# A change to a kernel

A Trainium2 kernel in Tile. Each change is traced through the code before it is run; then its result is given, and at the end why.

## The inputs

From the reference program:

~~~python
kernel_name = 'mk_gnn_resnorm_d1_gnn_r8_db2771'
_drawn_inputs = setup_inputs
def setup_inputs(seed: int=0):
    np.random.seed(seed)
    _w = jnp.asarray
    def _rec_inputs():
        import jax
        import jax.numpy as jnp
        _gk = jax.random.key(seed)
        x = -0.000202 + 1 * jax.random.normal(jax.random.fold_in(_gk, 1), (6250, 128), jnp.float32)
        _s = jax.random.randint(jax.random.fold_in(_gk, 2), (100000,), 0, 6250, jnp.int32)
        _d = jax.random.randint(jax.random.fold_in(_gk, 3), (100000,), 0, 6250, jnp.int32)
        _loop = jnp.arange(6250, dtype=jnp.int32)
        src = jnp.concatenate([_s, _d, _loop])
        dst = jnp.concatenate([_d, _s, _loop])
        _o = jnp.argsort(dst, stable=True)
        src = src[_o]
        dst = dst[_o]
        edge_attr_128 = -6.47781e-05 + 0.999943 * jax.random.normal(jax.random.fold_in(_gk, 11), (206250, 128), jnp.float32)
        return (x, src, dst, edge_attr_128)
    x, src, dst, edge_attr_128 = _rec_inputs()
    def _L0_gnn_setup():
        import jax, jax.numpy as jnp
        import numpy as np
        N_NODES = 6250
        N_EDGES = 200000
        DIM_H = 128
        N_HEADS = 8
        OUT_DIM = DIM_H // N_HEADS
        key = jax.random.key(seed)
        ks = jax.random.split(key, 7)
        scale = 1.0 / np.sqrt(DIM_H)
        return {'h': jax.random.normal(ks[0], (N_NODES, DIM_H), dtype=jnp.float32), 'edge_attr': jax.random.normal(ks[1], (N_EDGES, DIM_H), dtype=jnp.float32), 'WQ': jax.random.normal(ks[2], (DIM_H, DIM_H), dtype=jnp.float32) * scale, 'WK': jax.random.normal(ks[3], (DIM_H, DIM_H), dtype=jnp.float32) * scale, 'WV': jax.random.normal(ks[4], (DIM_H, DIM_H), dtype=jnp.float32) * scale, 'WE': jax.random.normal(ks[5], (DIM_H, DIM_H), dtype=jnp.float32) * scale, 'edge_index': jax.random.randint(ks[6], (2, N_EDGES), 0, N_NODES, dtype=jnp.int64)}
    _L0_gnn_all = _L0_gnn_setup()
    _L0_gnn_in = {k: v for k, v in _L0_gnn_all.items() if k in ('WQ', 'WK', 'WV', 'WE')}
    del _L0_gnn_all
    return {'x': x, 'src': src, 'dst': dst, 'edge_attr_128': edge_attr_128, 'L0_gnn_WQ': _L0_gnn_in['WQ'], 'L0_gnn_WK': _L0_gnn_in['WK'], 'L0_gnn_WV': _L0_gnn_in['WV'], 'L0_gnn_WE': _L0_gnn_in['WE']}
def setup_inputs(seed=0):
    import zlib
    import numpy as np
    out = dict(_drawn_inputs(seed))
    spreads = {}
    factors = {}
    for name, (base, spread) in spreads.items():
        noise = np.random.default_rng([zlib.crc32(name.encode()), seed]).standard_normal(out[name].shape)
        drawn = base * np.exp(spread * noise) if base else spread * noise
        out[name] = jnp.asarray(drawn.astype(out[name].dtype))
    for name, factor in factors.items():
        out[name] = (out[name] * factor).astype(out[name].dtype)
    return out
~~~

## The kernel

This version passes the check below.

~~~python
from contextlib import ExitStack
import concourse.bass as bass
import concourse.tile as tile
from concourse import mybir
from concourse.bass import ds
from concourse._compat import with_exitstack
F32 = mybir.dt.float32
I32 = mybir.dt.int32
BF16 = mybir.dt.bfloat16
U8 = mybir.dt.uint8
AF = mybir.ActivationFunctionType
ALU = mybir.AluOpType
AX = mybir.AxisListType
P = 128
N, E, D, H, DH = 6250, 206250, 128, 8, 16
NT = (E + P - 1) // P
EPAD = NT * P
B = 4
G = 4
HW = 64
HALF = 16
DRIFT = 24
LEFT, RIGHT = 1, 1
XC = LEFT + N + RIGHT
MW = D + H
CH = 8
GB = 13
XB = 12
LOCK = XB + 6
STEP = 3
GLEAD = 2
OHB = 3
TAIL = 8
NX = 7
LAST = NT - TAIL
QL = N // P
HEAD = 132
NG = (NT + G - 1) // G
AHEAD = 2
EB = 6
SLAG = 2
WT = 8
RC = 16
NJ = (NT + WT - 1) // WT
QW = 42
QP = 3
QROWS = QP * QW
QLOOK = 3
QREG = 16
COL0 = 26
COLP = (11,5)
COLN = 16
COLV = 70
COLL = 8
ROWB = 44
ROWR = 6
ROWN = 16
ROWL = 3
ROWW = 320
RING = 4096
MR = 3 * WT + 2
QR = 5
SUMS = 8
XT_AT = RING + P
NB = (N + P - 1) // P
def cut_batches():
    out, t = [], 0
    while t < NT:
        k = B
        if t >= NT - TAIL:
            k = 2 if NT - t > 3 else 1
        out.append(range(t, t + k))
        t += k
    return out
def column_tiles():
    batches = cut_batches()
    at = (COL0 + k * COLP[0] // COLP[1] for k in range(len(batches)))
    return [batches[b][-1] for b in at if b < len(batches) and batches[b][-1] < NT - TAIL - 4 * B]
def col_runs(v):
    n = len(column_tiles()) * (P - COLV, COLV)[v]
    return -(-n // (COLN * P))
def column_runs(srcT, v):
    import numpy as np
    cols = srcT.reshape(NT, P)[column_tiles()]
    cols = (cols[:, :P - COLV], cols[:, P - COLV:])[v].ravel()
    runs = np.zeros((col_runs(v) * P, COLN), cols.dtype)
    runs.ravel()[:len(cols)] = cols
    return np.ascontiguousarray(runs.reshape(col_runs(v), P, COLN).transpose(1, 0, 2).reshape(P, -1))
def row_tiles():
    batches = cut_batches()
    at = (ROWB + k * P // ROWR for k in range(len(batches)))
    return [batches[b][B - 2] for b in at if b < len(batches) and batches[b][-1] < NT - TAIL - 4 * B]
def row_runs():
    return -(-len(row_tiles()) * P // (ROWN * P))
def row_numbers(srcT):
    import numpy as np
    rows = srcT.reshape(NT, P)[row_tiles()].ravel()
    runs = np.zeros((row_runs() * P, ROWN), rows.dtype)
    runs.ravel()[:len(rows)] = rows
    return np.ascontiguousarray(runs.reshape(row_runs(), P, ROWN).transpose(1, 0, 2).reshape(P, -1))
def pair_of(t):
    return (t // (2 * G), t // G % 2) if t < LAST else (NT, 1)
def pair_start(k):
    return (2 * k * G * N + NT // 2) // NT - DRIFT
def window_start(t):
    k, half = pair_of(t)
    return QL * P + HW if k == NT else pair_start(k) + HALF * half
def q_built(j):
    return min(NB, (j * N // NJ + 3 * P - 1) // P)
@with_exitstack
def edge_attention(ctx: ExitStack, tc: tile.TileContext, x, xT, srcT, srcA, srcV, srcR, dstT, dstB, dst0, bnd, loB, onB, onQ, eaT,
                   wq, wkv, we, out, kv, qtab, qs, relD, relO):
    nc = tc.nc
    cp = ctx.enter_context(tc.tile_pool(name="const", bufs=1))
    xz = cp.tile([P, XC, 2], F32, name="xz")
    xT_sb = xz[:, :, 0]
    C0 = min(NT, HEAD)
    src_sb = [cp.tile([P, C0], I32, name="src0"), cp.tile([P, max(1, NT - C0)], I32, name="src1")]
    nc.sync.dma_start(src_sb[0], srcT[:, :C0])
    wkv_sb = cp.tile([D, 2 * D], F32, name="wkv_sb")
    nc.scalar.dma_start(wkv_sb, wkv)
    wq_sb = cp.tile([D, D], F32, name="wq_sb")
    we_sb = cp.tile([D, D], F32, name="we_sb")
    nc.scalar.dma_start(we_sb, we)
    nc.scalar.dma_start(wq_sb, wq)
    steps5 = cp.tile([MR, WT * HW], BF16, name="steps5")
    steps_q = cp.tile([QR, QROWS], BF16, name="steps_q")
    nc.sync.dma_start(steps_q, onQ)
    nc.sync.dma_start(steps5, onB)
    ones = cp.tile([P, 1], F32, name="ones")
    nc.vector.memset(ones, 1.0)
    iota_f = cp.tile([P, P], F32, name="iota_f")
    shift = cp.tile([P, 3 * P], F32, name="shift")
    ident = cp.tile([P, P], F32, name="ident")
    onehots = [cp.tile([P, 2, B, P], F32, name=f"onehot{i}") for i in range(OHB)]
    cnt_i = cp.tile([1, 1], I32, name="cnt_i")
    batches = cut_batches()
    nbat = len(batches)
    col_batches = [t // B for t in column_tiles()]
    row_batches = [t // B for t in row_tiles()]
    row_at = cp.tile([P, row_runs(), ROWN], I32, name="row_at")
    kv_flat = kv.rearrange("n f -> (n f)")
    col_at = [cp.tile([P, col_runs(v), COLN], I32, name=f"col_at{v}") for v in range(2)]
    def src_col(t):
        return src_sb[0][:, t:t + 1] if t < C0 else src_sb[1][:, t - C0:t - C0 + 1]
    with ExitStack() as fast:
        ip = fast.enter_context(tc.tile_pool(name="init", bufs=1))
        ep = fast.enter_context(tc.tile_pool(name="edges", bufs=EB))
        cuts = [XC * i // NX for i in range(NX + 1)]
        for i, (a, b) in enumerate(zip(cuts, cuts[1:])):
            st = ep.tile([P, CH * P], F32, name="ea")
            nc.sync.dma_start(st[:, :b - a], xT[:, a:b])
            if i % 2:
                nc.vector.tensor_copy(xT_sb[:, a:b], st[:, :b - a])
            else:
                nc.scalar.copy(xT_sb[:, a:b], st[:, :b - a])
        lo_sb = ip.tile([P, 2, 2], I32, name="lo_sb")
        nc.scalar.dma_start(lo_sb, loB.rearrange("(g p) h -> p g h", p=P))
        io_i = ip.tile([P, 3 * P], I32, name="io_i")
        nc.gpsimd.iota(io_i, pattern=[[1, 3 * P]], base=-P, channel_multiplier=-1)
        io2 = ip.tile([P, P], I32, name="io2")
        nc.gpsimd.iota(io2, pattern=[[1, P]], base=0, channel_multiplier=0)
        nc.vector.tensor_scalar(shift[:HW], io_i[:HW], 0, None, op0=ALU.is_equal)
        nc.vector.tensor_scalar(shift[HW:], io_i[HW:], HALF - HW, None, op0=ALU.is_equal)
        nc.vector.tensor_scalar(ident, io_i[:, P:2 * P], 0, None, op0=ALU.is_equal)
        for h in range(2):
            for tl in onehots:
                nc.vector.memset(tl[:, h, :, HW - HW * h:P - HW * h], 0.0)
        nc.vector.tensor_copy(iota_f, io2)
        dB_sb = [ip.tile([P, WT * P], I32, name="dB_sb", bufs=1)]
        nc.scalar.dma_start(dB_sb[0][:min(P, NJ)], dstB[:min(P, NJ)])
        bnd_c = ip.tile([P, (NJ + P - 1) // P], I32, name="bnd_c")
        nc.scalar.dma_start(bnd_c, bnd[1:].rearrange("o (g p) -> p (o g)", p=P))
        starts = ip.tile([1, NJ], I32, name="starts")
        nc.scalar.dma_start(starts, dst0)
        bnd_r = ip.tile([1, NJ], I32, name="bnd_r")
        nc.scalar.dma_start(bnd_r, bnd[:1, :NJ])
        nc.vector.tensor_tensor(starts, starts, bnd_r, op=ALU.min)
        nc.vector.tensor_scalar(starts, starts, QP, None, op0=ALU.mult)
        third = ip.tile([P, 1], I32, name="third")
        nc.gpsimd.iota(third, pattern=[[0, 1]], base=0, channel_multiplier=21846)
        nc.vector.tensor_scalar(third, third, 16, None, op0=ALU.arith_shift_right)
        node = ip.tile([P, 1], F32, name="node")
        nc.vector.tensor_copy(node, third)
        cn = ip.tile([P, 16], F32, name="cn")
        nc.vector.memset(cn, 0.0)
        counts = []
        def count(rows, cl, vals, hi):
            nc.vector.tensor_scalar(cl, vals, 0.0, float(hi), op0=ALU.max, op1=ALU.min)
            nc.vector.tensor_tensor(cl, cl, vals, op=ALU.is_equal)
            nc.vector.tensor_reduce(cn[:rows, len(counts):len(counts) + 1], cl, axis=AX.X, op=ALU.add)
            counts.append(rows)
        def from_window(i):
            a, k = i * P, min(P, NJ - i * P)
            if i == len(dB_sb):
                dB_sb.append(ip.tile([P, WT * P], I32, name="dB_sb", bufs=1))
                nc.sync.dma_start(dB_sb[i][:k], dstB[a:a + k])
            yield
            d = dB_sb[i]
            w = ip.tile([P, 1], F32, name="wq0", bufs=2)
            nc.vector.tensor_tensor(w[:k], d[:k, :1], bnd_c[:k, i:i + 1], op=ALU.min)
            r = ip.tile([P, WT * P], BF16, name="relq", bufs=1)
            nc.vector.tensor_scalar(r[:k], d[:k], w[:k], None, op0=ALU.subtract)
            nc.sync.dma_start(relD[a:a + k, 0], r[:k])
            cl = ep.tile([P, CH * P], F32, name="ea")
            nc.vector.tensor_tensor(cl[:k], r[:k], r[:k], op=ALU.mult)
            r2 = ip.tile([P, WT * P], BF16, name="relq2", bufs=1)
            nc.scalar.copy(r2[:k], cl[:k])
            nc.sync.dma_start(relD[a:a + k, 1], r2[:k])
            yield
            v = ip.tile([P, WT * P], BF16, name="relv", bufs=1)
            nc.vector.tensor_tensor(v[:k], cl[:k], r2[:k], op=ALU.subtract)
            nc.sync.dma_start(relD[a:a + k, 2], v[:k])
            yield
            cl = ep.tile([P, CH * P], F32, name="ea")
            u = ip.tile([P, 2, WT * P], BF16, name="relo", bufs=1)
            nc.vector.tensor_tensor(u[:k, 0].rearrange("p (h e) -> p h e", h=2),
                                    d[:k].rearrange("p (h e) -> p h e", h=2),
                                    lo_sb[:k, i, :, None].to_broadcast([k, 2, WT * P // 2]), op=ALU.subtract)
            nc.sync.dma_start(relO[a:a + k, 0], u[:k, 0])
            nc.vector.tensor_tensor(cl[:k], u[:k, 0], u[:k, 0], op=ALU.mult)
            nc.scalar.copy(u[:k, 1], cl[:k])
            nc.sync.dma_start(relO[a:a + k, 1], u[:k, 1])
            yield
            v = ip.tile([P, WT * P], BF16, name="relv", bufs=1)
            nc.vector.tensor_tensor(v[:k], cl[:k], u[:k, 1], op=ALU.subtract)
            nc.sync.dma_start(relO[a:a + k, 2], v[:k])
            for rel, hi in ((r, QW - 1), (u[:, 0], HW - 1)):
                yield
                cl = ep.tile([P, CH * P], F32, name="ea")
                count(k, cl[:k], rel[:k], hi)
        def late_loads():
            if NT > C0:
                nc.sync.dma_start(src_sb[1], srcT[:, C0:])
        def count_inside():
            nc.vector.tensor_reduce(cn[:, :1], cn, axis=AX.X, op=ALU.add)
            pc = psT.tile([1, 1], F32, name="pc", tag="oT")
            nc.tensor.matmul(pc, cn[:, :1], ones, start=True, stop=True)
            nc.vector.tensor_copy(cnt_i, pc)
        gp = fast.enter_context(tc.tile_pool(name="gather", bufs=GB))
        wp = fast.enter_context(tc.tile_pool(name="work", bufs=3))
        rp = fast.enter_context(tc.tile_pool(name="rows", bufs=2))
        sp = fast.enter_context(tc.tile_pool(name="sums", bufs=7))
        psE = fast.enter_context(tc.tile_pool(name="psE", bufs=1, space=bass.MemoryType.PSUM))
        psQ = fast.enter_context(tc.tile_pool(name="psQ", bufs=1, space=bass.MemoryType.PSUM))
        psT = fast.enter_context(tc.tile_pool(name="psT", bufs=2, space=bass.MemoryType.PSUM))
        psA = fast.enter_context(tc.tile_pool(name="psA", bufs=2, space=bass.MemoryType.PSUM))
        psX = fast.enter_context(tc.tile_pool(name="psX", bufs=1, space=bass.MemoryType.PSUM))
        psM = fast.enter_context(tc.tile_pool(name="psM", bufs=1, space=bass.MemoryType.PSUM))
        rows5 = [cp.tile([MR, P], BF16, name=f"rows5{i}") for i in range(3)]
        for tl in rows5:
            nc.vector.memset(tl, 1.0)
        exp_p = psX.tile([P, B, H], F32, name="exp_p")
        def pair_bank(i, name, shape):
            pool, tag = ((psE, "eps"), (psT, "oT"), (psQ, "qps"), (psT, "oT"))[i % 4]
            return pool.tile(shape, F32, name=name, tag=tag)
        KB = 4
        def table(b0):
            st = ep.tile([P, CH * P], F32, name="ea").rearrange("p (k f) -> p k f", k=KB)
            blocks = range(b0, min(NB, b0 + KB))
            for b in blocks:
                n = min(P, N - b * P)
                ps = pair_bank(b, "kvacc", [P, 2 * D])
                made = nc.tensor.matmul(ps[:n], xT_sb[:, LEFT + b * P:LEFT + b * P + n], wkv_sb,
                                        start=True, stop=True)
                if b % 2:
                    nc.vector.tensor_copy(st[:n, b - b0, :], ps[:n])
                else:
                    nc.scalar.copy(st[:n, b - b0, :], ps[:n])
            full = [b for b in blocks if (b + 1) * P <= N]
            if full:
                nc.sync.dma_start(
                    kv[b0 * P:(b0 + len(full)) * P].rearrange("(b p) f -> p b f", p=P),
                    st[:, :len(full), :])
            if len(full) < len(blocks):
                b = blocks[-1]
                nc.sync.dma_start(kv[b * P:N], st[:N - b * P, b - b0, :])
                nc.sync.dma_start(kv[N:N + 1, :1], ones[:1])
            return made
        manual = []
        xbs, stores, norms, pending, ready, finished, loaded_x = {}, [], [], [], [], [], set()
        built, qwork, loaded, regs, rels = [], [], {}, [], {}
        def q_rows(q):
            n = min(P, N - q * P)
            ps = psT.tile([P, D], F32, name="qrows", tag="oT")
            nc.tensor.matmul(ps[:n], xT_sb[:, LEFT + q * P:LEFT + q * P + n], wq_sb, start=True, stop=True)
            yield ps
            st = wp.tile([P, QP, D], BF16, name="qst", bufs=2)
            r1 = wp.tile([P, D], F32, name="qr1", bufs=2)
            yield nc.vector.tensor_copy(st[:n, 0, :], ps[:n])
            yield nc.vector.tensor_tensor(r1[:n], ps[:n], st[:n, 0, :], op=ALU.subtract)
            yield nc.vector.tensor_copy(st[:n, 1, :], r1[:n])
            yield nc.vector.tensor_tensor(st[:n, 2, :], r1[:n], st[:n, 1, :], op=ALU.subtract)
            nc.sync.dma_start(qs[q * P * QP:(q * P + n) * QP].rearrange("(p s) f -> p s f", s=QP), st[:n])
            built.append(q)
        def build_q(until, now):
            while qwork or (now and len(built) < until):
                if not qwork:
                    qwork.append([q_rows(len(built)), 0])
                qwork[0][1] += 1
                if next(qwork[0][0], None) is None:
                    qwork.pop()
                if not now:
                    break
        def load_q(j):
            if j >= NJ or j in loaded:
                return
            if j % QREG == 0:
                regs[:] = nc.values_load_multi_w_load_instructions(
                    starts[0:1, j:min(NJ, j + QREG)], engines=(mybir.EngineType.SP,),
                    min_val=0, max_val=(N - QW) * QP,
                    skip_runtime_bounds_check_because="starts are bounded by bnd")[1]
            loaded[j] = wp.tile([QROWS, D], BF16, name="qw", bufs=QLOOK + 2)
            nc.sync.dma_start(loaded[j], qs[ds(regs[j % QREG], QROWS), :])
        rows_q = [cp.tile([QR, WT * P], BF16, name=f"rows_q{i}") for i in range(3)]
        for tl in rows_q:
            nc.vector.memset(tl, 1.0)
        def load_rel(c):
            if c < NJ and c not in rels:
                rels[c] = rows_q[c % 3]
                nc.sync.dma_start(rels[c][:3], relD[c])
        chunks, aggs, sums, st8, expanded = {}, {}, {}, {}, {}
        ohs, ohTs = {}, {}
        def load_chunk(c):
            if c in chunks or c * CH >= NT:
                return
            n = min(CH, NT - c * CH) * P
            tl = ep.tile([P, CH * P], F32, name="ea")
            nc.sync.dma_start(tl[:, :n], eaT[:, c * CH * P:c * CH * P + n])
            chunks[c] = tl
        def ea_tiles(t, n):
            load_chunk(t // CH)
            j = t % CH * P
            return chunks[t // CH][:, j:j + n * P]
        def lag(b):
            return max(STEP, 12 - (b - LOCK) // 32)
        col_tiles, xz_bytes = {}, xz.rearrange("p n z -> p (n z)").bitcast(U8)
        used = [0]
        copied, projected = [0, 0], []
        share = [P - COLV, COLV]
        ahead, read, at_hand = [[], []], [0, 0], [None, None]
        def addresses(v):
            while len(ahead[v]) < 2 and read[v] < len(col_batches) * share[v]:
                r = read[v] // COLN
                read[v] += COLN
                ahead[v].append(nc.values_load_multi_w_load_instructions(
                    col_at[v][r % P:r % P + 1, r // P],
                    engines=((mybir.EngineType.Activation, mybir.EngineType.DVE)[v],),
                    min_val=XT_AT + 8 * LEFT - 4, max_val=XT_AT + 8 * (LEFT + N - 1),
                    skip_runtime_bounds_check_because="edges name nodes")[1])
        def column(at, n, dt):
            at = at.with_bounds(min_val=XT_AT + 8 * LEFT - 4, max_val=XT_AT + 8 * (LEFT + N - 1),
                                guaranteed_mod_val=0, out_of_modulus=4)
            return xz_bytes[:, ds(at - XT_AT, n)].bitcast(dt)
        def due(b, v, part):
            n = int((b + part - 1 - COL0 + COLL) * COLP[1] * share[v] / COLP[0] + 1e-6) // (1 + v) * (1 + v)
            return min(n, len(col_batches) * share[v])
        def copy(v):
            c, (k, i) = copied[v] % COLN, divmod(copied[v], share[v])
            if c == 0:
                addresses(v)
                at_hand[v] = ahead[v].pop(0)
            copied[v] += 1 + v
            if k not in col_tiles:
                col_tiles[k] = wp.tile([P, P], F32, name="xcol", bufs=6)
            to, at = col_tiles[k], at_hand[v]
            if v:
                i += share[0]
                nc.vector.tensor_tensor(to.bitcast(I32)[:, i:i + 2], column(at[c], 8, I32),
                                        column(at[c + 1], 8, I32), op=ALU.bitwise_or)
            else:
                nc.scalar.copy(to[:, i:i + 1], column(at[c], 4, F32))
        def columns(b, part=1.0):
            while copied[0] < due(b, 0, part):
                copy(0)
        def run(b, part):
            left = due(b, 1, part) - copied[1]
            if left >= COLN // 2 or 0 < left == len(col_batches) * share[1] - copied[1]:
                for i in range(COLN // 2):
                    if i == COLN // 4:
                        yield
                    if copied[1] < len(col_batches) * share[1]:
                        copy(1)
        row_tile, row_done, row_reg = {}, [0], [None]
        row_total = len(row_batches) * P
        def load_single(b, part):
            due = min(int((b + part - ROWB + ROWL) * ROWR) + P, row_total)
            while row_done[0] < due:
                k, i = divmod(row_done[0], P)
                c = row_done[0] % ROWN
                if c == 0:
                    r = row_done[0] // ROWN
                    row_reg[0] = nc.values_load_multi_w_load_instructions(
                        row_at[r % P:r % P + 1, r // P], engines=(mybir.EngineType.SP,),
                        min_val=0, max_val=(N - 1) * 2 * D, skip_runtime_bounds_check_because="edges name nodes")[1]
                if k not in row_tile:
                    row_tile[k] = rp.tile([P, ROWW], F32, name="rowkv")
                nc.sync.dma_start(row_tile[k][i:i + 1, :2 * D + 1], kv_flat[ds(row_reg[0][c], 2 * D + 1)][None, :])
                row_done[0] += 1
        def place_rows(b):
            if b in row_batches:
                nc.scalar.copy(gathered[b][:, B - 2, :], row_tile.pop(row_batches.index(b))[:, :2 * D])
        def project_columns(b):
            if b not in col_batches:
                return
            g = gathered[b]
            k = col_batches.index(b)
            pk = psT.tile([P, 2 * D], F32, name="colkv", tag="oT")
            nc.tensor.matmul(pk, col_tiles.pop(k), wkv_sb, start=True, stop=True)
            projected.append((g, pk))
        def place_columns():
            while projected:
                g, pk = projected.pop()
                nc.scalar.copy(g[:, B - 1, :], pk)
        def gather(b, made=None):
            rows, f = (x, D) if b < XB else (kv[:N], 2 * D)
            g = gp.tile([P, B, 2 * D], F32, name="kvrows")
            for i, t in enumerate(batches[b]):
                if b in col_batches and i == B - 1 or b in row_batches and i == B - 2:
                    continue
                k = min(P, (E - t * P + 63) // 64 * 64)
                if k < P:
                    nc.vector.memset(g[k:, i, :], 0.0)
                ins = nc.gpsimd.indirect_dma_start(
                    out=g[:k, i, :f], out_offset=None, in_=rows,
                    in_offset=bass.IndirectOffsetOnAxis(ap=src_col(t)[:k], axis=0))
                if i == 0 and b >= LOCK:
                    made = expanded[b - lag(b)]
                if i == 0 and made is not None:
                    tc.add_manual_dep(ins.ins, made.ins.name,
                                      mybir.DependencyInfo(mybir.DependencyClass.Sync, mybir.DependencyReason.DATA),
                                      reason="gathers keep to TensorE's pace")
            return g
        def project(g, n):
            pt = psT.tile([P, B, P], F32, name="xtps", tag="oT")
            for i in range(n):
                nc.tensor.transpose(pt[:, i, :], g[:, i, :D], ident)
            xgT = wp.tile([P, B, P], F32, name="xgT", tag="kq", bufs=2)
            nc.scalar.copy(xgT[:, :n], pt[:, :n])
            for i in range(0, n, 2):
                k = min(2, n - i)
                pk = pair_bank(i // 2, "kvps", [P, 2, 2 * D])
                for j in range(k):
                    nc.tensor.matmul(pk[:, j, :], xgT[:, i + j, :], wkv_sb, start=True, stop=True)
                nc.scalar.copy(g[:, i:i + k, :], pk[:, :k, :])
        def pairs(b):
            return 2 if b % 2 == 0 and b + 1 < nbat and batches[b + 1][-1] < LAST else 1
        def load_rows(c):
            if c < NJ and c not in rows_in:
                rows_in.add(c)
                nc.sync.dma_start(rows5[c % 3][:3 * WT], relO[c].rearrange("r (t e) -> (r t) e", t=WT))
        marks, rows_in = {}, set()
        def stage_0(b):
            if b in ohs:
                return
            t0, n, k = batches[b][0], len(batches[b]), pairs(b)
            m = psT.tile([P, 2 * B, HW], F32, name="marks", tag="oT")
            n_ = n if k == 1 else 2 * B
            i0 = t0 % WT
            nc.tensor.matmul(m[:, :n_].rearrange("p t w -> p (t w)"), rows5[t0 // WT % 3],
                             steps5[:, i0 * HW:(i0 + n_) * HW], start=True, stop=True)
            oh = onehots[used[0] % OHB]
            used[0] += 1
            h = pair_of(t0)[1]
            for i in range(k):
                ohs[b + i] = oh[:, h + i]
            marks[b] = m, oh, h, n, k
        def mark(b):
            if b not in marks:
                return
            m, oh, h, n, k = marks.pop(b)
            base = oh[:, h, :n, HW * h:HW * h + HW]
            if k == 2:
                (p_, *dims) = [list(x) for x in base.ap]
                base = bass.AP(tensor=base.tensor, offset=base.offset, ap=[p_, [B * P + HW, 2], *dims])
                m = m.rearrange("p (k b) w -> p k b w", k=2)
            else:
                m = m[:, :n]
            nc.scalar.activation(base, m, AF.Relu)
        marks_t = {}
        def stage_0t(b):
            if b in marks_t or b in ohTs:
                return
            t0, n = batches[b][0], len(batches[b])
            m = psM.tile([QROWS, B * P], F32, name="marks_t")
            for i in range(0, n * P, WT * P - t0 % WT * P):
                e0 = (t0 * P + i) % (WT * P)
                w = min(n * P - i, WT * P - e0)
                nc.tensor.matmul(m[:, i:i + w], steps_q, rels[(t0 * P + i) // (WT * P)][:, e0:e0 + w], start=True, stop=True)
            marks_t[b] = m, n
        def mark_t(b):
            if b not in marks_t:
                return
            m, n = marks_t.pop(b)
            ohTs[b] = wp.tile([QROWS, B * P], BF16, name="onehotT", bufs=4)
            nc.scalar.activation(ohTs[b][:, :n * P], m[:, :n * P], AF.Relu)
        def stage_a(b, g):
            t0, n = batches[b][0], len(batches[b])
            if b < XB:
                project(g, n)
            ohT = ohTs.pop(b)
            pq = psQ.tile([P, B, D], F32, name="qps")
            for i in range(n):
                expanded[b] = nc.tensor.matmul(pq[:, i, :], ohT[:, i * P:i * P + P], loaded[t0 // WT],
                                               start=True, stop=True)
            pe = psE.tile([P, B, D], F32, name="eps")
            ea = ea_tiles(t0, n)
            for i in range(n):
                nc.tensor.matmul(pe[:, i, :], ea[:, i * P:i * P + P], we_sb, start=True, stop=True)
            st8[b] = [n, g, pq, pe]
        def products(b):
            n, g, pq, pe = st8[b]
            t0 = wp.tile([P, B, D], F32, name="kq", bufs=2)
            nc.vector.tensor_tensor(t0[:, :n], g[:, :n, :D], pq[:, :n], op=ALU.mult)
            yield
            nc.vector.tensor_tensor(t0[:, :n], t0[:, :n], pe[:, :n], op=ALU.mult)
            st8[b] = [n, g, t0]
        def scores(b):
            n, g, t0 = st8[b]
            sc = wp.tile([P, B, H], F32, name="sc")
            nc.vector.tensor_reduce(sc[:, :n], t0[:, :n].rearrange("p b (h d) -> p b h d", h=H),
                                    axis=AX.X, op=ALU.add)
            yield
            nc.vector.tensor_scalar(sc[:, :n], sc[:, :n], -20.0, 20.0, op0=ALU.max, op1=ALU.min)
            st8[b] = [n, g, sc]
        def weigh(b):
            n, g, sc = st8[b]
            nc.scalar.activation(exp_p[:, :n], sc[:, :n], AF.Exp, scale=0.25)
            m = wp.tile([P, B, MW], F32, name="msg")
            nc.scalar.activation(m[:, :n, D:], sc[:, :n], AF.Exp, scale=0.25)
            st8[b] = [n, g, m]
        def windows(q):
            return [(k, pair_start(k) - q * P) for k in range(min(NT, LAST + 2 * G - 1) // (2 * G))
                    if -HW - HALF < pair_start(k) - q * P < P]
        def add_windows(ps, q, first, stop):
            parts = windows(q)
            for i, (k, s) in enumerate(parts):
                nc.tensor.matmul(ps, shift[:, P - s:2 * P - s], sums[k // 2][:, k % 2],
                                 start=first and i == 0, stop=stop and i == len(parts) - 1)
        fins = {}
        def finish(q):
            ps = psT.tile([P, MW], F32, name="finps", tag="oT")
            add_windows(ps, q, True, True)
            if q % 2 == 0:
                fins[q] = sp.tile([P, 2, MW], F32, name="fin", bufs=2)
            fin = fins[q - q % 2]
            nc.scalar.copy(fin[:, q % 2], ps)
            if q % 2:
                q -= 1
                pending.append(layernorm(nc, sp, fins.pop(q), xbs.pop(q), out, q, 2, stores))
        def messages(b):
            n, g, m = st8[b]
            nc.vector.tensor_tensor(
                m[:, :n, :D].rearrange("p b (h d) -> p b h d", h=H),
                g[:, :n, D:].rearrange("p b (h d) -> p b h d", h=H),
                exp_p[:, :n, :, None].to_broadcast([P, n, H, DH]), op=ALU.mult)
        def stage_c(b):
            (n, g, m), oh = st8.pop(b), ohs.pop(b)
            for i in range(n):
                t = batches[b][i]
                k, half = pair_of(t)
                q = t * N // NT // P
                if q % 2 == 0 and q < NB and q not in loaded_x:
                    loaded_x.add(q)
                    xbs[q] = load_x(nc, sp, x, q, min(2, NB - q))
                final = k == NT
                u = k if final else k // 2
                first = u not in aggs
                if first:
                    aggs[u] = psA.tile([P, 2, MW], F32, name="agg")
                    if final:
                        add_windows(aggs[u][:, 0], QL, True, False)
                tail = k == NT if t == NT - 1 else pair_of(t + 1)[0] != k
                nc.tensor.matmul(aggs[u][:, 0 if final else k % 2], oh[:, i, :], m[:, i, :],
                                 start=not final and t % (2 * G) == 0, stop=tail)
                if tail and final:
                    norms.extend(late + pending)
                    late.clear()
                    pending.clear()
                    while norms:
                        fill()
                    norms.append(layernorm(nc, sp, aggs.pop(u)[:, :1], xbs.pop(QL), out, QL, 1, stores))
                elif tail and (k % 2 == 1 or t == LAST - 1):
                    sums[u] = sp.tile([P, 2, MW], F32, name="sum", bufs=SUMS)
                    nc.scalar.copy(sums[u][:, :k % 2 + 1], aggs.pop(u)[:, :k % 2 + 1])
                    while len(finished) < QL and all(v // 2 <= u for v, _ in windows(len(finished))):
                        ready.append(len(finished))
                        finished.append(u)
        gathered = {b: gather(b) for b in range(2)}
        for b0 in range(0, NB, KB):
            made = table(b0)
            if b0 < 4 * KB:
                a = XC * b0 // (4 * KB)
                nc.vector.memset(xz[:, a:XC * (b0 + KB) // (4 * KB), 1], 0.0)
            if b0 == 2 * KB:
                load_chunk(0)
            for b in range(len(gathered), min(XB, nbat)):
                if (b - 2 if b < 5 else b) * KB > b0:
                    break
                gathered[b] = gather(b, made=made)
        assert len(gathered) == min(XB, nbat)
        window = from_window(0)
        for _ in range(5):
            next(window)
        build_q(q_built(QLOOK + 2), True)
        nc.sync.dma_start(row_at, srcR.rearrange("p (r c) -> p r c", c=ROWN))
        nc.vector.tensor_scalar(row_at, row_at, 2 * D, None, op0=ALU.mult)
        for v in range(2):
            nc.sync.dma_start(col_at[v], (srcA, srcV)[v].rearrange("p (r c) -> p r c", c=COLN))
            nc.vector.tensor_scalar(col_at[v], col_at[v], 8, XT_AT + 8 * LEFT, op0=ALU.mult, op1=ALU.add)
        odd = col_at[1].rearrange("p r (c z) -> p (r c) z", z=2)[:, :, 1]
        nc.vector.tensor_scalar(odd, odd, 4, None, op0=ALU.subtract)
        load_rel(0)
        load_rel(1)
        load_rows(0)
        load_rows(1)
        for j in range(QLOOK):
            load_q(j)
        def fill(rows=True):
            if qwork and rows and (qwork[0][1] >= 3 or not manual):
                build_q(0, False)
            elif norms and next(norms[0], None) is None:
                norms.pop(0)
        held, late = [], []
        for b in range(nbat + 4):
            on = b < nbat
            if b >= XB and not manual:
                manual.append(fast.enter_context(tc.manual_schedule()))
            held += [(b + SLAG, store) for store in stores]
            stores.clear()
            if held and (held[0][0] <= b or b >= nbat):
                held.pop(0)[1]()
            if b < nbat:
                load_chunk(batches[b][0] // CH + EB - 3)
                if batches[b][0] % WT == 0:
                    load_rows(batches[b][0] // WT + 1)
                    load_rel(batches[b][0] // WT + 2)
                load_q(batches[b][0] // WT + QLOOK)
                g = gathered.pop(b)
                if b == min(XB, nbat - 1):
                    late_loads()
                if b in (12, 13):
                    next(window, None)
                if b == 14:
                    for _ in window:
                        pass
                    window = from_window(1) if NJ > P else iter(())
                    next(window, None)
                if b >= 20 and b % 4 == 0:
                    next(window, None)
                if b == 0:
                    for u in range(min(2, nbat)):
                        stage_0t(u)
                        mark_t(u)
                stage_a(b, g)
                if b + GLEAD < nbat and b + GLEAD not in gathered:
                    gathered[b + GLEAD] = gather(b + GLEAD)
            norms.extend(late)
            late[:] = pending
            pending.clear()
            if b >= nbat:
                norms.extend(late)
                late.clear()
            made = products(b - 1) if 0 <= b - 1 < nbat else iter(())
            summed = scores(b - 2) if 0 <= b - 2 < nbat else iter(())
            if on and b >= XB:
                load_single(b, 0.5)
            next(made, None)
            for _ in run(b, 0.5) if on else ():
                fill(False)
            fill(False)
            next(made, None)
            next(summed, None)
            for _ in run(b, 1.0) if on else ():
                fill()
            fill()
            fill()
            next(summed, None)
            if 0 <= b - 3 < nbat:
                messages(b - 3)
            if 0 <= b - 2 < nbat:
                weigh(b - 2)
            while qwork and b > XB and qwork[0][1] < 3:
                build_q(0, False)
            place_columns()
            if 0 <= b - 1 < nbat:
                stage_0(b - 1)
            if b + 2 < nbat:
                stage_0t(b + 2)
            if b < nbat:
                columns(b)
            mark(b - 1)
            if b + 2 < nbat:
                mark_t(b + 2)
            for _ in range(len(ready) if b >= nbat - 2 else 1):
                if ready:
                    finish(ready.pop(0))
            if b == min(60, nbat):
                count_inside()
            if 0 <= b - 3 < nbat:
                stage_c(b - 3)
            if b < nbat:
                load_single(b, 1.0)
                project_columns(b + GLEAD)
                place_rows(b + GLEAD)
                build_q(q_built(min(NJ - 1, batches[b][0] // WT + QLOOK + 2)), True)
                if not qwork and len(built) < q_built(
                        min(NJ - 1, batches[min(nbat - 1, b + 3)][0] // WT + QLOOK + 2)):
                    qwork.append([q_rows(len(built)), 1])
                    next(qwork[0][0])
            if b == min(80, nbat + 1):
                inside = nc.values_load(cnt_i[0:1, 0:1], min_val=0, max_val=2 * EPAD,
                                        skip_runtime_bounds_check_because="two counts of EPAD edges")
        assert not ready and len(finished) == QL
        norms.extend(late + pending)
        while norms:
            fill()
        for store in [f for _, f in held] + stores:
            store()
    with tc.If(inside != 2 * E):
        any_order(tc, x, xT_sb, srcT, dstT, eaT, wq_sb, we_sb, iota_f, out, kv, qtab)
@with_exitstack
def any_order(ctx, tc, x, xT_sb, srcT, dstT, eaT, wq_sb, we_sb, iota_f, out, kv, qtab):
    nc = tc.nc
    ap = ctx.enter_context(tc.tile_pool(name="any", bufs=1))
    lp = ctx.enter_context(tc.tile_pool(name="anyl", bufs=2))
    ps1 = ctx.enter_context(tc.tile_pool(name="anyps", bufs=2, space=bass.MemoryType.PSUM))
    for b in range(NB):
        n = min(P, N - b * P)
        ps = ps1.tile([P, D], F32, name="qtps")
        nc.tensor.matmul(ps[:n], xT_sb[:, LEFT + b * P:LEFT + b * P + n], wq_sb, start=True, stop=True)
        st = lp.tile([P, D], F32, name="qts")
        nc.scalar.copy(st[:n], ps[:n])
        nc.sync.dma_start(qtab[b * P:b * P + n], st[:n])
    acc = ap.tile([P, NB, MW], F32, name="acc")
    nc.vector.memset(acc, 0.0)
    with tc.For_i(0, NT, 1) as t:
        ea = lp.tile([P, P], F32, name="aea")
        nc.sync.dma_start(ea, eaT[:, ds(t * P, P)])
        si = lp.tile([P, 1], I32, name="asi")
        nc.sync.dma_start(si, srcT[:, ds(t, 1)])
        di = lp.tile([P, 1], I32, name="adi")
        nc.sync.dma_start(di, dstT[:, ds(t, 1)])
        df = lp.tile([P, 1], F32, name="adf")
        nc.vector.tensor_copy(df, di)
        qi = lp.tile([P, 1], I32, name="aqi")
        nc.vector.tensor_scalar(qi, df, 0.0, None, op0=ALU.max)
        g = lp.tile([P, 2 * D], F32, name="ag")
        nc.gpsimd.indirect_dma_start(out=g[:], out_offset=None, in_=kv,
                                     in_offset=bass.IndirectOffsetOnAxis(ap=si[:, 0:1], axis=0))
        gq = lp.tile([P, D], F32, name="agq")
        nc.gpsimd.indirect_dma_start(out=gq[:], out_offset=None, in_=qtab,
                                     in_offset=bass.IndirectOffsetOnAxis(ap=qi[:, 0:1], axis=0))
        pe = ps1.tile([P, D], F32, name="aeps")
        nc.tensor.matmul(pe, ea, we_sb, start=True, stop=True)
        nc.vector.tensor_tensor(gq, gq, g[:, :D], op=ALU.mult)
        nc.vector.tensor_tensor(gq, gq, pe, op=ALU.mult)
        sc = lp.tile([P, H], F32, name="asc")
        nc.vector.tensor_reduce(sc, gq.rearrange("p (h d) -> p h d", h=H), axis=AX.X, op=ALU.add)
        nc.vector.tensor_scalar(sc, sc, -20.0, 20.0, op0=ALU.max, op1=ALU.min)
        m = lp.tile([P, MW], F32, name="amsg")
        nc.scalar.activation(m[:, D:], sc, AF.Exp, scale=0.25)
        nc.vector.tensor_tensor(m[:, :D].rearrange("p (h d) -> p h d", h=H),
                                g[:, D:].rearrange("p (h d) -> p h d", h=H),
                                m[:, D:, None].to_broadcast([P, H, DH]), op=ALU.mult)
        dq = lp.tile([P, NB], F32, name="adq")
        nc.vector.tensor_scalar(dq, iota_f[:, :NB], -float(P), df, op0=ALU.mult, op1=ALU.add)
        oh = lp.tile([P, NB, P], F32, name="aoh", bufs=1)
        nc.vector.tensor_tensor(oh, iota_f[:, None, :].to_broadcast([P, NB, P]),
                                dq[:, :, None].to_broadcast([P, NB, P]), op=ALU.is_equal)
        for b0 in range(0, NB, 3):
            k = min(3, NB - b0)
            pa = ps1.tile([P, 3, MW], F32, name="aagg")
            for b in range(k):
                nc.tensor.matmul(pa[:, b, :], oh[:, b0 + b, :], m, start=True, stop=True)
            nc.vector.tensor_tensor(acc[:, b0:b0 + k, :], acc[:, b0:b0 + k, :], pa[:, :k, :], op=ALU.add)
    for b in range(NB):
        stores = []
        for _ in layernorm(nc, lp, acc[:, b:b + 1, :], load_x(nc, lp, x, b, 1), out, b, 1, stores):
            pass
        stores[0]()
def load_x(nc, sp, x, q, k):
    n = min(P, N - q * P)
    xb = sp.tile([P, k, D], F32, name="xb", bufs=2)
    nc.sync.dma_start(xb[:n], x[q * P:q * P + (k - 1) * P + n].rearrange("(b p) f -> p b f", p=n))
    return xb
def layernorm(nc, sp, agg, xb, out, q, k, stores):
    n = min(P, N - q * P)
    def new(name, *w):
        return sp.tile([P, k, *w], F32, name=name, bufs=2)
    rz, h, st, mv, v, y, vh, w = (new(*a) for a in (
        ("rz", H), ("h", D), ("st", 6), ("mv", 2), ("v", 1), ("y", 1), ("vh", 1), ("w", 1)))
    vec = nc.vector
    yield vec.tensor_scalar(rz[:n], agg[:n, :, D:], 1e-6, None, op0=ALU.add)
    yield vec.reciprocal(rz[:n], rz[:n])
    yield vec.tensor_tensor(h[:n].rearrange("p b (h d) -> p b h d", h=H),
                            agg[:n, :, :D].rearrange("p b (h d) -> p b h d", h=H),
                            rz[:n, :, :, None].to_broadcast([n, k, H, DH]), op=ALU.mult)
    yield vec.tensor_tensor(h[:n], h[:n], xb[:n], op=ALU.add)
    for i in range(k):
        yield vec.bn_stats(st[:n, i], h[:n, i])
    for i in range(k):
        yield vec.bn_aggr(mv[:n, i], st[:n, i])
    yield vec.tensor_scalar(v[:n], mv[:n, :, 1:2], 1e-5, None, op0=ALU.add)
    yield vec.tensor_scalar(y[:n].bitcast(I32), v[:n].bitcast(I32), -0.5, float(0x5F3759DF),
                            op0=ALU.mult, op1=ALU.add)
    yield vec.tensor_scalar(vh[:n], v[:n], -0.5, None, op0=ALU.mult)
    for _ in range(3):
        yield vec.tensor_tensor(w[:n], y[:n], y[:n], op=ALU.mult)
        yield vec.tensor_tensor(w[:n], w[:n], vh[:n], op=ALU.mult)
        yield vec.scalar_tensor_tensor(y[:n], w[:n], 1.5, y[:n], op0=ALU.add, op1=ALU.mult)
    for i in range(k):
        yield vec.tensor_scalar(h[:n, i], h[:n, i], mv[:n, i, 0:1], y[:n, i], op0=ALU.subtract, op1=ALU.mult)
    stores.append(lambda: nc.sync.dma_start(
        out[q * P:q * P + (k - 1) * P + n].rearrange("(b p) f -> p b f", p=n), h[:n]))
def on_rows():
    import ml_dtypes
    import numpy as np
    j = np.arange(HW, dtype=np.float32)
    c = 1 - j * j
    hi = c.astype(ml_dtypes.bfloat16)
    rows = np.zeros((3 * WT + 2, WT, HW), ml_dtypes.bfloat16)
    for t in range(WT):
        rows[t, t], rows[WT + t, t], rows[2 * WT + t, t] = 2 * j, -1, -1
    rows[3 * WT], rows[3 * WT + 1] = hi, c - hi.astype(np.float32)
    return rows.reshape(-1, WT * HW)
def on_rows_q():
    import ml_dtypes
    import numpy as np
    j = (np.arange(QROWS) // QP).astype(np.float32)
    c = 1 - j * j
    hi = c.astype(ml_dtypes.bfloat16)
    return np.stack([2 * j, -np.ones_like(j), -np.ones_like(j), hi.astype(np.float32),
                     c - hi.astype(np.float32)]).astype(ml_dtypes.bfloat16)
def kernel(x, src, dst, edge_attr_128, L0_gnn_WQ, L0_gnn_WK, L0_gnn_WV, L0_gnn_WE):
    import numpy as np
    import concourse.bacc as bacc
    from concourse.bass_utils import run_bass_kernel_spmd
    x = np.ascontiguousarray(x)
    src, dst, ea = np.asarray(src), np.asarray(dst), np.asarray(edge_attr_128)
    xT = np.zeros((D, XC), x.dtype)
    xT[:, LEFT:LEFT + N] = x.T
    srcT = np.zeros(EPAD, src.dtype)
    srcT[:E] = src
    dstT = np.full(EPAD, -1, dst.dtype)
    dstT[:E] = dst
    eaT = np.zeros((D, EPAD), ea.dtype)
    eaT[:, :E] = ea.T
    arrays = {
        "x": x,
        "xT": xT,
        "srcT": np.ascontiguousarray(srcT.reshape(NT, P).T),
        "srcA": column_runs(srcT, 0),
        "srcV": column_runs(srcT, 1),
        "srcR": row_numbers(srcT),
        "dstT": np.ascontiguousarray(dstT.reshape(NT, P).T),
        "dstB": np.concatenate([dstT, np.full(NJ * WT * P - EPAD, -1, dst.dtype)]).reshape(NJ, WT * P),
        "dst0": np.ascontiguousarray(dstT[None, ::WT * P]),
        "bnd": np.broadcast_to(
            np.array([min(N, P * q_built(j)) - QW for j in range((NJ + P - 1) // P * P)], np.int32),
            (2, (NJ + P - 1) // P * P)).copy(),
        "loB": np.array([window_start(min(g, NG - 1) * G) for g in range((NJ + P - 1) // P * P * 2)],
                        np.int32).reshape(-1, 2),
        "onB": on_rows(),
        "onQ": on_rows_q(),
        "eaT": eaT,
        "wq": np.ascontiguousarray(L0_gnn_WQ),
        "wkv": np.ascontiguousarray(np.concatenate([np.asarray(L0_gnn_WK), np.asarray(L0_gnn_WV)], 1)),
        "we": np.ascontiguousarray(L0_gnn_WE),
    }
    nc = bacc.Bacc("TRN2", target_bir_lowering=False, num_devices=1, dynamic_dma_scratch_size=RING)
    args = {k: nc.dram_tensor(k, a.shape, mybir.dt.from_np(a.dtype), kind="ExternalInput").ap()
            for k, a in arrays.items()}
    args["out"] = nc.dram_tensor("out", (N, D), F32, kind="ExternalOutput").ap()
    args["kv"] = nc.dram_tensor("kv", (N + 1, 2 * D), F32, kind="Internal").ap()
    args["qs"] = nc.dram_tensor("qs", (N * QP, D), BF16, kind="Internal").ap()
    args["relO"] = nc.dram_tensor("relO", (NJ, 3, WT * P), BF16, kind="Internal").ap()
    args["relD"] = nc.dram_tensor("relD", (NJ, 3, WT * P), BF16, kind="Internal").ap()
    args["qtab"] = nc.dram_tensor("qtab", (N, D), F32, kind="Internal").ap()
    with tile.TileContext(nc) as tc:
        edge_attention(tc, **args)
    r = run_bass_kernel_spmd(nc, [arrays], core_ids=[0])
    return r.results[0]["out"]
~~~

## The check

Each version is built for the chip and then run in the instruction-level simulator with its race detector on. The run must end, and the outputs must be finite and agree with the reference within bounds. A version can fail by a data race, a semaphore race, a deadlock, NaN or inf, wrong values, a read of memory that it has not written, or a refusal by the build. The simulator fills memory that was never written with NaN and refuses most reads of bytes that still belong to an earlier tile. Tile gives a tile its slot at its first write; tiles of one tag take their slots in the order in which the code first writes them, while other ready work may be reordered; a deadlock over slots is found when the kernel is built.

## Change 1, to the kernel above

~~~diff
--- before.py
+++ after.py
@@ -129,6 +129,7 @@
     nc.sync.dma_start(steps5, onB)
     ones = cp.tile([P, 1], F32, name="ones")
     nc.vector.memset(ones, 1.0)
+    minus = cp.tile([P, P], BF16, name="minus")
     iota_f = cp.tile([P, P], F32, name="iota_f")
     shift = cp.tile([P, 3 * P], F32, name="shift")
     ident = cp.tile([P, P], F32, name="ident")
@@ -163,6 +164,7 @@
         nc.vector.tensor_scalar(shift[:HW], io_i[:HW], 0, None, op0=ALU.is_equal)
         nc.vector.tensor_scalar(shift[HW:], io_i[HW:], HALF - HW, None, op0=ALU.is_equal)
         nc.vector.tensor_scalar(ident, io_i[:, P:2 * P], 0, None, op0=ALU.is_equal)
+        nc.vector.tensor_scalar(minus, ident, -1.0, None, op0=ALU.mult)
         for h in range(2):
             for tl in onehots:
                 nc.vector.memset(tl[:, h, :, HW - HW * h:P - HW * h], 0.0)
@@ -280,6 +282,22 @@
         manual = []
         xbs, stores, norms, pending, ready, finished, loaded_x = {}, [], [], [], [], [], set()
         built, qwork, loaded, regs, rels = [], [], {}, [], {}
+        def store_q(q, n, st):
+            nc.sync.dma_start(qs[q * P * QP:(q * P + n) * QP].rearrange("(p s) f -> p s f", s=QP), st[:n])
+            built.append(q)
+        def q_parts(q):
+            n = min(P, N - q * P)
+            st = wp.tile([P, QP, D], BF16, name="qst", bufs=2)
+            for i in range(QP):
+                ps = psT.tile([P, D], F32, name="qrows", tag="oT")
+                nc.tensor.matmul(ps[:n], xT_sb[:, LEFT + q * P:LEFT + q * P + n], wq_sb, start=True, stop=i == 0)
+                for j in range(i):
+                    nc.tensor.matmul(ps[:n], minus[:n, :n], st[:n, j, :], start=False, stop=j == i - 1)
+                yield ps
+                nc.scalar.copy(st[:n, i, :], ps[:n])
+                if i < QP - 1:
+                    yield ps
+            store_q(q, n, st)
         def q_rows(q):
             n = min(P, N - q * P)
             ps = psT.tile([P, D], F32, name="qrows", tag="oT")
@@ -291,14 +309,12 @@
             yield nc.vector.tensor_tensor(r1[:n], ps[:n], st[:n, 0, :], op=ALU.subtract)
             yield nc.vector.tensor_copy(st[:n, 1, :], r1[:n])
             yield nc.vector.tensor_tensor(st[:n, 2, :], r1[:n], st[:n, 1, :], op=ALU.subtract)
-            nc.sync.dma_start(qs[q * P * QP:(q * P + n) * QP].rearrange("(p s) f -> p s f", s=QP), st[:n])
-            built.append(q)
+            store_q(q, n, st)
         def build_q(until, now):
-            while qwork or (now and len(built) < until):
+            while qwork or (now is not False and len(built) < until):
                 if not qwork:
-                    qwork.append([q_rows(len(built)), 0])
-                qwork[0][1] += 1
-                if next(qwork[0][0], None) is None:
+                    qwork.append((q_parts if manual else q_rows)(len(built)))
+                if next(qwork[0], None) is None:
                     qwork.pop()
                 if not now:
                     break
@@ -617,7 +633,7 @@
         for j in range(QLOOK):
             load_q(j)
         def fill(rows=True):
-            if qwork and rows and (qwork[0][1] >= 3 or not manual):
+            if qwork and rows and not manual:
                 build_q(0, False)
             elif norms and next(norms[0], None) is None:
                 norms.pop(0)
@@ -678,20 +694,20 @@
             next(summed, None)
             if 0 <= b - 3 < nbat:
                 messages(b - 3)
-            if 0 <= b - 2 < nbat:
-                weigh(b - 2)
-            while qwork and b > XB and qwork[0][1] < 3:
-                build_q(0, False)
-            place_columns()
             if 0 <= b - 1 < nbat:
                 stage_0(b - 1)
             if b + 2 < nbat:
                 stage_0t(b + 2)
-            if b < nbat:
-                columns(b)
             mark(b - 1)
             if b + 2 < nbat:
                 mark_t(b + 2)
+            if 0 <= b - 2 < nbat:
+                weigh(b - 2)
+            if manual:
+                build_q(0, False)
+            place_columns()
+            if b < nbat:
+                columns(b)
             for _ in range(len(ready) if b >= nbat - 2 else 1):
                 if ready:
                     finish(ready.pop(0))
@@ -704,10 +720,12 @@
                 project_columns(b + GLEAD)
                 place_rows(b + GLEAD)
                 build_q(q_built(min(NJ - 1, batches[b][0] // WT + QLOOK + 2)), True)
-                if not qwork and len(built) < q_built(
+                if manual:
+                    build_q(q_built(min(NJ - 1, batches[min(nbat - 1, b + 6)][0] // WT + QLOOK + 2)), None)
+                elif not qwork and len(built) < q_built(
                         min(NJ - 1, batches[min(nbat - 1, b + 3)][0] // WT + QLOOK + 2)):
-                    qwork.append([q_rows(len(built)), 1])
-                    next(qwork[0][0])
+                    qwork.append(q_rows(len(built)))
+                    next(qwork[0])
             if b == min(80, nbat + 1):
                 inside = nc.values_load(cnt_i[0:1, 0:1], min_val=0, max_val=2 * EPAD,
                                         skip_runtime_bounds_check_because="two counts of EPAD edges")
~~~

### Trace

1. The hunks, in order.
- `minus`: a new constant tile in `cp`, [128,128] BF16, 256 bytes a partition.
- `minus = ident * -1.0` on VectorE, after `ident` is written.
- `store_q` factors out the DMA to `qs`. `q_parts` is new: three PSUM tiles of tag `oT` in `psT` (2 slots), `st` of tag `qst` (2 slots), matmuls with `minus`, ScalarE copies.
- `q_rows` now ends in `store_q`.
- `build_q`: `qwork` holds bare generators; `now=None` may start a block and takes one step; `q_parts` is chosen once `manual` is set.
- `fill` steps the Q work only before `manual`.
- Loop body: `stage_0`, `stage_0t`, `mark`, `mark_t` move ahead of `weigh`, `place_columns`, `columns`; one `build_q(0, False)` is added under `manual`.
- Loop end: under `manual`, `build_q(q_built(...b + 6...), None)`.

2. Operands. `minus` is written under that name from `ident`, bf16 in SBUF, exact for -1 and 0. The group is an fp32 matmul with `start=True`, then bf16 matmuls `minus[:n, :n]`, `st[:n, j, :]` with `start=False`, on the same partitions and columns. The Trainium skill, "PSUM — Partial Sum Buffer", states that a matmul without the first flag adds where an earlier matmul set the bit. For the last block n = 106, all write `ps[:106]`. Each group is issued inside one `next`, into its own bank. Part i is bf16(Q minus parts j < i), and each part j was copied at an earlier step. The three parts match those of `q_rows`.

3. Steps of `q_parts`. S1: matmul 0. S2: copy 0. S3: matmuls 1. S4: copy 1. S5: matmuls 2. S6: copy 2, store, generator ends and is popped. There are two step points a trip: mid (after `weigh`) and end. A block started at an end point puts S1, S3, S5 at end points and S2, S4, S6 at mid points. A `qrows` tile is therefore live from the end of trip b to the mid of trip b+1.

4. Users of tag `oT` in one trip under `manual` (b ≥ 12, so `project` is over; `count_inside` at trip 60 left aside), in the new order:
- `stage_0(b - 1)` writes `marks`.
- `mark(b - 1)` frees it.
- The mid step frees `qrows`.
- `place_columns()` frees `colkv`.
- `finish` writes and frees `finps`.
- `project_columns(b + GLEAD)` writes `colkv`.
- The end step writes `qrows`.

In the passing order `place_columns()` and the drain `while qwork and b > XB and qwork[0][1] < 3` came before `stage_0`. That drain covered the two reads of `ps`, so both slots were free for `marks`. Now `stage_0` comes first. Question: can `colkv` and `qrows` both be live when `stage_0` asks for a slot?

5. When `stage_0` takes a tile. `if b in ohs: return`. For even u, `pairs(u)` is 2 and fills `ohs[u]` and `ohs[u + 1]`. `ohs.pop` in `stage_c(b - 3)` comes later than `stage_0(u + 1)`. A `marks` tile is therefore made only for even u = b - 1, on odd trips. The conflict needs an even trip e that ends with both `colkv` and `qrows` written.

6. Column batches: `COL0 + k * 11 // 5` gives 26, 28, 30, 32, 34, 37, 39, 41, 43, 45, 48, 50, 52, 54, 56, 59 and on; `t // B` returns the same index. `project_columns(e + 2)` makes `colkv` at the end of trips 24, 26, 28, 30, 32, then 35 to 43 odd, then 46 to 54 even.

7. Q schedule. NT = 1612, NJ = 202, `batches[b][0] // WT` = b // 2. `q_built(j)` = (j·6250 // 202 + 383) // 128.
- j = 5: 154 + 383 = 537, so 4.
- j = 9: 278, giving 661, so 5 (j = 8: 630, 4).
- j = 13: 402, giving 785, so 6 (j = 12: 754, 5).
- j = 17: 525, giving 908, so 7 (j = 16: 878, 6).
- j = 21: 649, giving 1032, so 8 (j = 20: 1001, 7).

Before `manual`, j = (b + 3) // 2 + 5 reaches 9 at b = 5 and 12 at b = 11: block 4 is built, block 5 is not begun. Under `manual`, j = (b + 6) // 2 + 5.
- b = 12: j = 14, until 6, block 5 takes S1 at the end of 12. S3 falls at the end of 13, S5 at the end of 14, S6 at the mid of 15.
- j = 17 at b = 18: block 6 takes S1 at 18, S3 at 19, S5 at 20.
- j = 21 at b = 26: block 7 takes S1 at the end of 26.

The forced call with `True` uses j = b // 2 + 5, which is 18 at b = 26 (until 7, already built), so it adds nothing there.

8. Trips before 26. At the ends of 12, 14, 18 and 20 only `qrows` is live, and `marks` takes the other slot. At the end of 24 only `colkv` is live, and `marks` of trip 25 takes the other slot. These go through.

9. Trips 26 and 27. At the end of 26, 28 is in `col_batches`, so `pk = psT.tile(..., name="colkv", tag="oT")` is written. Then S1 of block 7 writes `qrows`. Both slots are held. Trip 27 runs `stage_0(26)`: 26 is not in `ohs`, so `m = psT.tile(..., name="marks", tag="oT")` needs a third slot.
- `colkv` is freed by `nc.scalar.copy(g[:, B - 1, :], pk)` in `place_columns`.
- `qrows` is freed by `nc.scalar.copy(st[:n, i, :], ps[:n])` at the mid step.
- Both are ScalarE instructions written after `mark(26)`, which is `nc.scalar.activation(base, m, AF.Relu)` and reads `m`.

Neither copy depends on `marks` through data, so a free scheduler could lift one. The region is inside `tc.manual_schedule()`, entered at b = 12. The lines of that context are not printed; by its name and by the hand interleaving in the loop, it keeps the written order. The PSUM page cited above states that the ScalarE queue is strict FIFO. With that order the Relu waits on the `marks` matmul, the matmul waits on a slot, and both slot releases stand behind the Relu. The cycle is closed. Trips 28 and 29 would repeat it, with S5 of block 7 and column batch 30.

10. Remaining places.
- `stage_0t` and `mark_t` use `psM`, one slot, written and read in the same trip. `onehotT` keeps its counts.
- `weigh(b - 2)` still follows `messages(b - 3)`, so `exp_p` is read before it is rewritten.
- `place_columns` still precedes `stage_a` of its batch: `colkv` for batch 28 is placed in trip 27.
- `load_q(j)` stays covered by the `True` call.
- `columns(b)` still precedes `project_columns(b + 2)`.
- SBUF grows by 256 bytes a partition; the total is not formed here.

11. Weighing. The arithmetic and operands of `q_parts` hold. The one fault found is three live `oT` tiles against two slots at trip 27, with both releasing copies queued behind the consumer of the third. It is fixed by compile-time indices and should be found when the kernel is built. The open point is whether the manual region lets ready ScalarE copies overtake the Relu; if it does, the version could pass. The forecast is a deadlock over the `oT` slots.

Verdict before the run: it deadlocks (chance of passing: 17 in 100).

### Result

The version deadlocked.

~~~text
DeadlockException: Deadlock detected!
Tile marks_3713 (needed by I-3714, InstMatmult from kernel.py::476) is waiting for a slot of tag 'oT' of pool 'psT' (bufs=2); all of that tag's slots are held by colkv_3587, qrows_3590.
Tile kvrows_5713 (needed by I-5716, InstDMACopy from kernel.py::440) is waiting for a slot of tag 'kvrows' (without tag= or offset=, a tile's tag is its name) of pool 'gather' (bufs=13); all of that tag's slots are held by kvrows_2629, kvrows_2873, kvrows_3061, kvrows_3372, kvrows_3602, kvrows_3859, kvrows_4084, kvrows_4319, kvrows_4541, kvrows_4787, kvrows_5009, kvrows_5240, kvrows_5467.
If the tiles on a line above must be live at the same time, raise bufs= for their tag or give some of them another tag.
  line 898, in kernel: with tile.TileContext(nc) as tc:
~~~

## Trying a fix

Step 9 found it: `marks_3713` is the tile of `stage_0(26)`, and the holders `colkv_3587` and `qrows_3590` fill both `oT` slots. The `kvrows` line follows from that stall. A repair must free one holder before `stage_0`; `place_columns()` needs nothing from the marks.

~~~diff
--- before.py
+++ after.py
@@ -695,4 +695,5 @@
             if 0 <= b - 3 < nbat:
                 messages(b - 3)
+            place_columns()
             if 0 <= b - 1 < nbat:
                 stage_0(b - 1)
@@ -706,5 +707,4 @@
             if manual:
                 build_q(0, False)
-            place_columns()
             if b < nbat:
                 columns(b)
~~~

The `colkv` copy now stands before the Relu of `mark`, so `marks` gets its slot while `qrows` keeps the other. `mark` and the middle step then free both before `finish` and `project_columns`. The call with `True` drains a begun block at the trip's end, one `qrows` at a time beside `colkv`, so two slots suffice. A pass is likely; the mixed fp32 and bf16 accumulation group has not yet been run. Chance of passing: 85 in 100.

The patched version passed the check.

The run confirms that freeing `colkv` first lets the schedule complete and the check pass; the patched version was not run on a chip. The patch cures the fault. It gives up one part of the new order: the `colkv` copy again precedes the marks. It now also precedes `weigh`, which it followed both in the passing kernel and in change 1. Freeing a holder before `stage_0` is not the only possible repair, as "must" suggests: by the code, taking S1 of no Q block on a trip whose end writes `colkv` would also leave a slot for `marks`; no run tested that. Moving the middle `build_q(0, False)` ahead of `stage_0` instead would free `qrows`, by the code; no run tested that alone.

## Why change 1 failed

Three tiles of a tag cannot be live on two slots when both releasing copies stand, on one in-order engine, behind the reader of the third. The message states the slot shortage. That the manual region holds ScalarE to the written order is inferred from the runs; its lines are not printed. Before the change, `place_columns()` and the drain `while qwork and b > XB and qwork[0][1] < 3` stood ahead of `stage_0`, so both slots were released first.

On a chip. The build stops while the instructions are being ordered, so no program exists and nothing reaches a chip.

The trace in hindsight. Step 9 decided it, building on steps 4 to 7. Step 3 is false after S2: the call `build_q(..., True)` at the end of every trip loops `while qwork` without a break, so a block that takes S1 at the end of trip b and S2 at the mid of trip b+1 takes S3 to S6 together at the end of trip b+1. The later step times in step 7 are therefore false (block 5 is stored at the end of 13, block 6 at the end of 19), no `qrows` tile is live at the ends of 14 and 20 as step 8 claims, and the repeat on trips 28 and 29 in step 9 does not occur, since block 7 would be stored at the end of 27. The S1 times 12, 18 and 26 hold, and the conflict at trip 27 needs only S1 of block 7. Step 5 is too wide: from batch 400 on `pairs` returns 1, so near the end every batch gets its own `marks` tile, on even trips too. The column batches end before that, so the forecast does not change.

Step 9 rested on the unprinted `tc.manual_schedule()` and said so. The result settles the doubt of step 11: the releasing ScalarE copies were not lifted ahead of the stalled work. The trip number 27 is not printed in the message and stands on the recount alone. The patched version keeps `minus` and `q_parts` unchanged, which settles steps 2 and 10 for the simulator's check, including the SBUF total that step 10 did not form.

To carry over. When a change reorders calls inside a `tc.manual_schedule()` loop, count for each shared pool tag the tiles that stay live across the trip boundary, on the trips where the periodic schedules coincide. Check that enough of the reads which free the slots are written before the consumer of the next tile of that tag on the same engine.
